# A change to a kernel

A Trainium2 kernel in Tile. Each change is traced through the code before it is run; then its result is given, and at the end why.

## The inputs

The reference program's inputs, by name, type and shape:

~~~text
x: float32 [625, 768]
src: int32 [20625]
dst: int32 [20625]
L0_gnn_W: float32 [768, 768]
L0_gnn_b: float32 [768]
L0_ffn_norm1_w: float32 [768]
L0_ffn_norm3_w: float32 [768]
L0_ffn_gate_w: float32 [8, 768]
L0_ffn_w1: float32 [8, 1024, 768]
L0_ffn_b1: float32 [8, 1024]
L0_ffn_w2: float32 [8, 768, 1024]
L0_ffn_b2: float32 [8, 768]
L0_ffn_w3: float32 [8, 1024, 768]
L0_ffn_b3: float32 [8, 1024]
L0_ffn_fc1_w: float32 [2048, 768]
L0_ffn_fc1_b: float32 [2048]
L0_ffn_fc2_w: float32 [768, 2048]
L0_ffn_fc2_b: float32 [768]
L1_gnn_W_fc: float32 [64, 64]
L1_gnn_attn_l: float32 [12, 64]
L1_gnn_attn_r: float32 [12, 64]
L1_gnn_W_res: float32 [64, 64]
L1_ffn_norm_w: float32 [768]
L1_ffn_router_w: float32 [8, 768]
L1_ffn_gate_w: float32 [8, 1536, 768]
L1_ffn_up_w: float32 [8, 1536, 768]
L1_ffn_down_w: float32 [8, 768, 1536]
~~~

## The kernel

This version passes the check below. Parts that the changes do not touch are left out, as marked.

~~~python
import numpy as np
import concourse.bass as bass
import concourse.tile as tile
from concourse import mybir
from concourse.bass import ds
from concourse.masks import make_identity
F32 = mybir.dt.float32
F16 = mybir.dt.float16
BF16 = mybir.dt.bfloat16
I32 = mybir.dt.int32
U32 = mybir.dt.uint32
AF = mybir.ActivationFunctionType
OP = mybir.AluOpType
AX = mybir.AxisListType
PSUM = bass.MemoryType.PSUM
ENG = mybir.EngineType
P = 128
N = 625
T = 5
NT = T * P
D = 768
C6 = D // P
HF = D // 2
H = 12
DH = 64
NE = 8
EDGES = 20625
ECH = 162
SLACK = 8
WS = 256.0
IWS = 1.0 / WS
RT8 = 8.0 ** 0.5
CAPS = [256, 192, 176, 160, 152, 152, 136, 128]
SLOTS = sum(CAPS)
BASES = [sum(CAPS[:r]) for r in range(NE)]
OVF0 = 4096.0
ROWS = NT + P
def blocks_of(caps):
    out = []
    for r, cap in enumerate(caps):
        out.append([(o, min(P, cap - o)) for o in range(0, cap, P)])
    return out
class Kern:
    def __init__(self, tc, A, caps=None, slack=SLACK):
        self.tc, self.nc, self.A = tc, tc.nc, A
        self.caps = list(caps or CAPS)
        self.bases = [sum(self.caps[:r]) for r in range(NE)]
        self.slots = sum(self.caps)
        self.blocks = blocks_of(self.caps)
        self.block_ids, n = [], 0
        for b in self.blocks:
            self.block_ids.append(list(range(n, n + len(b))))
            n += len(b)
        self.nb = n
        self.slack = slack
    def bcast(self, ap, shape, axis):
        for a in sorted(axis if isinstance(axis, (list, tuple)) else [axis]):
            ap = ap.unsqueeze(a)
        return ap.to_broadcast(shape)
    def rsqrt(self, pool, v, n):
        nc = self.nc
        sh = pool.tile([P, n], I32, name="rq_i")
        nc.vector.tensor_scalar(sh, v.bitcast(I32), 1, None, op0=OP.logical_shift_right)
        y = pool.tile([P, n], I32, name="rq_y")
        nc.vector.tensor_scalar(y, sh, -1.0, float(0x5F3759DF), op0=OP.mult, op1=OP.add)
        cur = y.bitcast(F32)
        for _ in range(4):
            a = pool.tile([P, n], F32, name="rq_a")
            nc.vector.tensor_tensor(a, cur, cur, op=OP.mult)
            b = pool.tile([P, n], F32, name="rq_b")
            nc.vector.scalar_tensor_tensor(b, a, -0.5, v, op0=OP.mult, op1=OP.mult)
            nxt = pool.tile([P, n], F32, name="rq_c")
            nc.vector.scalar_tensor_tensor(nxt, b, 1.5, cur, op0=OP.add, op1=OP.mult)
            cur = nxt
        return cur
    def stats(self, pool, x, mv):
        nc = self.nc
        st = pool.tile([P, 2, 6], F32, name="bn")
        for i in range(2):
            nc.vector.bn_stats(st[:, i, :], x[:, i * HF:(i + 1) * HF])
        nc.vector.bn_aggr(mv, st)
    def split_w(self, st, h, l):
        nc = self.nc
        nc.scalar.activation(h, st, AF.Copy, scale=WS)
        nc.vector.scalar_tensor_tensor(l, st, WS, h, op0=OP.mult, op1=OP.subtract)
    def to_T(self, ps, tag, x, t, th, tl):
        nc = self.nc
        for g in range(2):
            pt = ps.tile([P, 512], F32, name=tag)
            for c in range(3):
                k = 3 * g + c
                nc.tensor.transpose(pt[:, c * P:(c + 1) * P], x[:, k * P:(k + 1) * P], self.idf)
            v = pt[:, :3 * P].rearrange("p (c n) -> p c n", c=3)
            hh = th[:, 3 * g:3 * g + 3, t * P:(t + 1) * P]
            nc.scalar.activation(hh, v, AF.Copy)
            nc.vector.tensor_tensor(tl[:, 3 * g:3 * g + 3, t * P:(t + 1) * P], v, hh, op=OP.subtract)
    def row(self, name, i):
        a = self.A["rows"]
        t = self.rows.tile([P, D], F32, name="row")
        self.nc.sync.dma_start(t, a[i:i + 1, :].to_broadcast([P, D]))
        return t
    def consts(self, pool):
        nc = self.nc
        self.idf = pool.tile([P, P], F32, name="idf")
        make_identity(nc, self.idf)
        self.idh = pool.tile([P, P], F16, name="idh")
        nc.vector.tensor_copy(self.idh, self.idf)
        w = self.slots + P
        self.iota = pool.tile([P, w], F16, name="iota")
        nc.gpsimd.iota(self.iota, pattern=[[1, w]], base=0, channel_multiplier=0,
                       allow_small_or_imprecise_dtypes=True)
        self.pidx = pool.tile([P, 1], F32, name="pidx")
        nc.gpsimd.iota(self.pidx, pattern=[[0, 1]], base=0, channel_multiplier=1,
                       allow_small_or_imprecise_dtypes=True)
        self.iof = pool.tile([P, P], F32, name="iof")
        nc.gpsimd.iota(self.iof, pattern=[[1, P]], base=0, channel_multiplier=0,
                       allow_small_or_imprecise_dtypes=True)
        self.ones_h = pool.tile([P, P], F16, name="ones_h")
        nc.vector.memset(self.ones_h, 1.0)
        self.ones_f = pool.tile([P, P], F32, name="ones_f")
        nc.vector.memset(self.ones_f, 1.0)
        self.tri = pool.tile([P, P], F16, name="tri")
        nc.vector.tensor_scalar(self.tri, self.iof, self.pidx, None, op0=OP.is_gt)
        self.last = pool.tile([P, 1], F32, name="last")
        nc.vector.tensor_scalar(self.last, self.pidx, float(N - (T - 1) * P), None, op0=OP.is_lt)
        self.dummy = pool.tile([P, 1], F32, name="dummy")
        nc.vector.tensor_scalar(self.dummy, self.pidx, float(NT), None, op0=OP.add)
        self.ndummy = pool.tile([P, 1], F32, name="ndummy")
        nc.vector.tensor_scalar(self.ndummy, self.dummy, -1.0, None, op0=OP.mult)
        self.lt8 = pool.tile([P, NE, NE], F32, name="lt8")
        for e in range(NE):
            nc.vector.tensor_scalar(self.lt8[:, e, :], self.iof[:, :NE], float(e), None, op0=OP.is_lt)
        self.capt = pool.tile([P, 2, NE], F32, name="capt")
# ... lines 134 to 136 left out
        self.step = pool.tile([P, T], F32, name="step")
        for j in range(T):
            nc.vector.memset(self.step[:, j:j + 1], float(P * j))
    def gnn0(self):
        tc, nc, A = self.tc, self.nc, self.A
        X = self.X
        with tc.tile_pool(name="g0", bufs=1) as g0, \
                tc.tile_pool(name="g0s", bufs=2) as sm, \
                tc.tile_pool(name="g0p", bufs=2, space=PSUM) as ps:
            C = g0.tile([P, T, NT], F32, name="C")
            e_i = g0.tile([P, 2, ECH], I32, name="e_i")
# ... lines 148 to 150 left out
            e_f = g0.tile([P, 2, ECH], F32, name="e_f")
            nc.vector.tensor_copy(e_f, e_i)
            wst = []
            for j in range(3):
                w = self.wst.tile([P, 2 * D], F32, name="wst")
# ... lines 156 to 158 left out
            mv = g0.tile([P, T, 2], F32, name="mv")
            for t in range(T):
                self.stats(sm, X[:, t, :], mv[:, t, :])
            ve = g0.tile([P, T], F32, name="ve")
            nc.vector.tensor_scalar(ve, mv[:, :, 1], 1e-5, None, op0=OP.add)
            r0 = self.rsqrt(sm, ve, T)
            xTh = g0.tile([P, C6, NT], F16, name="xTh")
            xTl = g0.tile([P, C6, NT], F16, name="xTl")
            for t in range(T):
                xl = sm.tile([P, D], F32, name="xl")
# ... lines 169 to 171 left out
            Wh = g0.tile([P, C6, D], F16, name="Wh")
            Wl = g0.tile([P, C6, D], F16, name="Wl")
# ... lines 174 to 176 left out
            hf = g0.tile([P, T, D], F32, name="hf")
            for t in range(T):
                for g in range(2):
                    ph = ps.tile([P, 512], F32, name="tp")
# ... lines 181 to 188 left out
            deg = g0.tile([P, T], F32, name="deg")
# ... lines 190 to 198 left out
            for k in range(ECH):
                os_ = sm.tile([P, NT], F16, name="os", bufs=4)
                nc.vector.tensor_scalar(os_, self.iota[:, :NT], e_f[:, 0, k:k + 1], None, op0=OP.is_equal)
                for t in range(spans[k][0], spans[k][1] + 1):
                    od = sm.tile([P, P], F16, name="od", bufs=4)
                    nc.vector.tensor_scalar(od, self.iota[:, t * P:(t + 1) * P], e_f[:, 1, k:k + 1], None,
                                            op0=OP.is_equal)
                    if k == first[t]:
                        pc[t] = ps.tile([P, 2, 512], F32, name="pc")
# ... lines 208 to 213 left out
            dsum = g0.tile([P, 1], F32, name="dsum")
            nc.vector.tensor_reduce(dsum, deg, axis=AX.X, op=OP.add)
            pt = ps.tile([P, 512], F32, name="tp")
            nc.tensor.matmul(pt[:, :1], self.ones_f, dsum, start=True, stop=True)
            miss = g0.tile([P, 1], F32, name="miss")
            nc.vector.tensor_scalar(miss, pt[:, :1], float(EDGES), float(ECH), op0=OP.not_equal, op1=OP.mult)
            miss_i = g0.tile([P, 1], I32, name="miss_i")
# ... lines 221 to 223 left out
            with tc.If(todo > 0):
                nc.vector.memset(C, 0.0)
                nc.vector.memset(deg, 0.0)
                with tc.For_i(0, todo, 1) as k:
                    os_ = sm.tile([P, NT], F16, name="os", bufs=4)
                    nc.vector.tensor_scalar(os_, self.iota[:, :NT], e_f[:, 0, ds(k, 1)], None, op0=OP.is_equal)
                    for t in range(T):
                        od = sm.tile([P, P], F16, name="od", bufs=4)
                        nc.vector.tensor_scalar(od, self.iota[:, t * P:(t + 1) * P], e_f[:, 1, ds(k, 1)], None,
                                                op0=OP.is_equal)
                        pcg = ps.tile([P, 2, 512], F32, name="pc")
# ... lines 235 to 242 left out
            CTh = g0.tile([P, T, NT], F16, name="CTh")
            CTl = g0.tile([P, T, NT], F16, name="CTl")
            for s in range(T):
                for g in range(2):
                    nn = 3 if g == 0 else 2
                    pt = ps.tile([P, 512], F32, name="tp")
# ... lines 249 to 254 left out
            dg1 = g0.tile([P, T], F32, name="dg1")
            nc.vector.tensor_scalar(dg1, deg, 1.0, None, op0=OP.add)
            dinv = self.rsqrt(sm, dg1, T)
            gh = g0.tile([P, T, D], F16, name="gh")
            gl = g0.tile([P, T, D], F16, name="gl")
# ... lines 260 to 264 left out
            for t in range(T):
                po = ps.tile([P, 2, 512], F32, name="pc")
# ... lines 267 to 271 left out
                for i, (lhs, rhs, s) in enumerate(todo_mm):
                    for g in range(2):
                        nc.tensor.matmul(po[:, g, :HF], lhs, rhs[:, s, g * HF:(g + 1) * HF],
                                         start=i == 0, stop=i == len(todo_mm) - 1)
                xv = X[:, t, :].rearrange("p (g n) -> p g n", g=2)
                nc.vector.scalar_tensor_tensor(xv, po[:, :, :HF], dinv[:, t:t + 1], xv,
                                               op0=OP.mult, op1=OP.add)
    def attention(self, xfT):
        tc, nc, A = self.tc, self.nc, self.A
        X = self.X
        xTh, xTl = xfT
        w1n = self.row("norm1", 1)
        w3n = self.row("norm3", 2)
        with tc.tile_pool(name="at", bufs=1) as at, \
                tc.tile_pool(name="ats", bufs=2) as sm, \
                tc.tile_pool(name="atp", bufs=2, space=PSUM) as ps:
            mv = at.tile([P, T, 2], F32, name="mv")
            for t in range(T):
                self.stats(sm, X[:, t, :], mv[:, t, :])
            ve = at.tile([P, T], F32, name="ve")
            nc.vector.tensor_scalar(ve, mv[:, :, 1], 1e-5, None, op0=OP.add)
            r1 = self.rsqrt(sm, ve, T)
            v2 = at.tile([P, T], F32, name="v2")
            nc.vector.tensor_tensor(v2, r1, r1, op=OP.mult)
            nc.vector.tensor_tensor(v2, v2, mv[:, :, 1], op=OP.mult)
            nc.vector.tensor_scalar(v2, v2, 1e-5, None, op0=OP.add)
            r2 = self.rsqrt(sm, v2, T)
            r2s = at.tile([P, T], F32, name="r2s")
            nc.vector.tensor_scalar(r2s, r2, 1.0 / RT8, None, op0=OP.mult)
            XL = at.tile([P, T, D], F32, name="XL")
            nat = at.tile([P, T, H, 3 * DH], F16, name="nat")
            KA = at.tile([P, H, NT], F16, name="KA")
            KB = at.tile([P, H, NT], F16, name="KB")
            for t in range(T):
                nc.vector.tensor_scalar(XL[:, t, :], X[:, t, :], mv[:, t, 0:1], r1[:, t:t + 1],
                                        op0=OP.subtract, op1=OP.mult)
                xn = sm.tile([P, D], F32, name="xn")
                nc.vector.scalar_tensor_tensor(xn, XL[:, t, :], r2s[:, t:t + 1], w1n, op0=OP.mult, op1=OP.mult)
                xv = xn.rearrange("p (h d) -> p h d", h=H)
                nc.scalar.activation(nat[:, t, :, :DH], xv, AF.Copy)
                nc.vector.tensor_tensor(nat[:, t, :, DH:2 * DH], xv, nat[:, t, :, :DH], op=OP.subtract)
                nc.gpsimd.tensor_copy(nat[:, t, :, 2 * DH:], nat[:, t, :, :DH])
                for o, K in ((0, KA), (DH, KB)):
                    for g in range(3):
                        pt = ps.tile([P, 4, 2 * P], F16, name="pt")
                        for j in range(4):
                            nc.tensor.transpose(pt[:, j, :P], nat[:, t, 4 * g + j, o:o + P], self.idh)
                        dst = K[:, 4 * g:4 * g + 4, t * P:(t + 1) * P]
                        if o == 0:
                            nc.scalar.activation(dst, pt[:, :, :P], AF.Copy)
                        else:
                            nc.vector.tensor_copy(dst, pt[:, :, :P])
            ssq = at.tile([P, T], F32, name="ssq")
            for t in range(T):
                tb = slice(t * P, (t + 1) * P)
                acc = ps.tile([P, H, DH], F32, name="acc", bufs=1)
                den = sm.tile([P, H], F32, name="den")
                for h in range(H):
                    s = ps.tile([P, 1024], F32, name="s")
                    for a, b in ((0, 512), (512, N)):
                        nc.tensor.matmul(s[:, a:b], KA[:, h, tb], KA[:, h, a:b], start=True, stop=False)
                        nc.tensor.matmul(s[:, a:b], KB[:, h, tb], KA[:, h, a:b], start=False, stop=True)
                    nm = sm.tile([P, 1], F32, name="nm", bufs=4)
                    nc.vector.tensor_reduce(nm, s[:, :N], axis=AX.X, op=OP.max, negate=True)
                    pr = sm.tile([P, N], F32, name="pr", bufs=3)
                    nc.scalar.activation(pr, s[:, :N], AF.Exp, bias=nm, accum_out=den[:, h:h + 1])
                    PTh = sm.tile([P, T, P], F16, name="PTh", bufs=3)
                    PTl = sm.tile([P, T, P], F16, name="PTl", bufs=3)
                    for g in range(2):
                        ks = (0, 1, 2) if g == 0 else (3, 4)
                        pt = ps.tile([P, 4, P], F32, name="pt")
                        for j, k in enumerate(ks):
                            n = min(P, N - k * P)
                            nc.tensor.transpose(pt[:n, j, :], pr[:, k * P:k * P + n], self.idf)
                        for lo, m, n in ((0, 3, P),) if g == 0 else ((3, 1, P), (4, 1, N - 4 * P)):
                            src = pt[:n, lo - 3 * g:lo - 3 * g + m, :]
                            nc.scalar.activation(PTh[:n, lo:lo + m, :], src, AF.Copy)
                            nc.vector.tensor_tensor(PTl[:n, lo:lo + m, :], src, PTh[:n, lo:lo + m, :],
                                                    op=OP.subtract)
                    for k in range(T):
                        n = min(P, N - k * P)
                        vh, vl = nat[:n, k, h, :DH], nat[:n, k, h, DH:2 * DH]
                        o = acc[:, h, :]
                        nc.tensor.matmul(o, PTh[:n, k, :], vh, start=k == 0, stop=False)
                        nc.tensor.matmul(o, PTh[:n, k, :], vl, start=False, stop=False)
                        nc.tensor.matmul(o, PTl[:n, k, :], vh, start=False, stop=k == T - 1)
                rd = sm.tile([P, H], F32, name="rd")
                nc.vector.reciprocal(rd, den)
                nc.vector.tensor_scalar(rd, rd, RT8, None, op0=OP.mult)
                for h in range(H):
                    hs = slice(h * DH, (h + 1) * DH)
                    nc.vector.scalar_tensor_tensor(XL[:, t, hs], acc[:, h, :], rd[:, h:h + 1], XL[:, t, hs],
                                                   op0=OP.mult, op1=OP.add)
                nc.gpsimd.tensor_tensor(X[:, t, :], X[:, t, :], XL[:, t, :], op=OP.add)
                junk = sm.tile([P, D], F32, name="junk")
                nc.scalar.activation(junk, XL[:, t, :], AF.Square, accum_out=ssq[:, t:t + 1])
                self.normed(sm, ps, "pt", XL[:, t, :], ssq[:, t:t + 1], 1e-5, w3n, t, xTh, xTl)
    def normed(self, sm, ps, tag, x, ssq, eps, wrow, t, xTh, xTl):
        nc = self.nc
        ms = sm.tile([P, 1], F32, name="ms")
        nc.vector.tensor_scalar(ms, ssq, 1.0 / D, eps, op0=OP.mult, op1=OP.add)
        r = self.rsqrt(sm, ms, 1)
        xf = sm.tile([P, D], F32, name="xf")
        nc.vector.scalar_tensor_tensor(xf, x, r[:, 0:1], wrow, op0=OP.mult, op1=OP.mult)
        nc.gpsimd.dma_start(self.xf_d[t * P:(t + 1) * P, :], xf)
        self.to_T(ps, tag, xf, t, xTh, xTl)
    def route(self, key, sm, xfT, ps):
        tc, nc, A = self.tc, self.nc, self.A
        xTh, xTl = xfT
        R = {}
        big = self.rt
        def tl(shape, dt=F32, name="x"):
            return big.tile(shape, dt, name="rt_" + name)
        gst = tl([P, C6, NE], F32, "gst")
        nc.sync.dma_start(gst, A["gate_" + key])
        gw = tl([P, C6, 2, NE], F16, "gw")
        nc.scalar.activation(gw[:, :, 0, :], gst, AF.Copy, scale=WS)
        nc.vector.scalar_tensor_tensor(gw[:, :, 1, :], gst, WS, gw[:, :, 0, :], op0=OP.mult, op1=OP.subtract)
        lg = tl([P, T, NE], F32, "lg")
        pl = ps.tile([P, T, 2, NE], F32, name="xt")
# ... lines 392 to 399 left out
        nc.vector.tensor_reduce(mx, lg, axis=AX.X, op=OP.max)
# ... lines 401 to 404 left out
        nc.vector.tensor_reduce(sm_, pe, axis=AX.X, op=OP.add)
# ... lines 406 to 426 left out
        pp = ps.tile([P, T + 1, NE], F32, name="xt")
# ... lines 428 to 440 left out
        nc.vector.tensor_reduce(rank, cube, axis=AX.X, op=OP.add)
# ... lines 442 to 452 left out
        nc.vector.tensor_reduce(order, cube2, axis=AX.X, op=OP.add)
# ... lines 454 to 463 left out
        nc.vector.tensor_reduce(nblk, steps, axis=AX.X, op=OP.add)
        nc.vector.tensor_tensor(cube, self.lt8, self.bcast(nblk, [P, NE, NE], 1), op=OP.mult)
        ovb = tl([P, NE], F32, "ovb")
        nc.vector.tensor_reduce(ovb, cube, axis=AX.X, op=OP.add)
        ovt = tl([P, 1], F32, "ovt")
        nc.vector.tensor_reduce(ovt, nblk, axis=AX.X, op=OP.add)
# ... lines 470 to 473 left out
        nc.vector.tensor_scalar(diff, ovb, float(P), OVF0, op0=OP.mult, op1=OP.add)
        nc.vector.tensor_tensor(diff, diff, capE, op=OP.subtract)
        nc.vector.tensor_tensor(diff, diff, baseE, op=OP.subtract)
        slot = tl([P, T, NE], F32, "slot")
# ... lines 478 to 481 left out
        nc.vector.tensor_tensor(slot, slot, ge, op=OP.add)
# ... lines 483 to 505 left out
        pi = ps.tile([P, self.nb, 6], F32, name="xt")
        for i, (k, t) in enumerate([(k, t) for k in range(2) for t in range(T)]):
            selb = big.tile([P, self.slots + P], BF16, name="rt_selb", bufs=1)
# ... lines 509 to 533 left out
    def x_of(self, R, suf, blocks, ids, cap):
        nc, ps = self.nc, self.eps
        xh = self.xp.tile([P, C6, max(self.caps)], F16, name="xh")
        xl = self.xp.tile([P, C6, max(self.caps)], F16, name="xl")
        for (o, n), b in zip(blocks, ids):
            xg = self.xp.tile([P, D], F32, name="xg")
# ... lines 540 to 542 left out
            for g in range(2):
                pt = ps.tile([P, 3, P], F32, name="xt")
# ... lines 545 to 551 left out
    def weights(self, src, n):
        st = self.wst.tile([P, 2 * D], F32, name="wst")
        h = self.whl.tile([P, 2 * D], F16, name="wh")
        l = self.whl.tile([P, 2 * D], F16, name="wl")
        self.nc.sync.dma_start(st[:, :n], src)
        self.split_w(st[:, :n], h[:, :n], l[:, :n])
        return h, l
    def stage1(self, key, e, x, cap):
        nc, A, ps = self.nc, self.A, self.eps
        xh, xl = x
        w13, nf = A["w13_" + key], {"0": 8, "1": 12}[key]
        bt = None
        if key == "0":
            bt = self.ex.tile([P, 22], F32, name="bt")
            nc.sync.dma_start(bt, A["bias_0"][ds(e, 1)].rearrange("o p n -> (o p) n"))
            nc.vector.tensor_scalar(bt[:, 8:16], bt[:, 8:16], WS, None, op0=OP.mult)
        hh = self.ex.tile([P, 12, max(self.caps)], F16, name="hh")
        hl = self.ex.tile([P, 12, max(self.caps)], F16, name="hl")
        for f in range(nf):
            wh, wl = self.weights(w13[ds(e, 1), f].rearrange("o p n -> (o p) n"), 2 * D)
            pa = ps.tile([P, 2, 256], F32, name="ag")
# ... lines 573 to 579 left out
            si = self.ex.tile([P, max(self.caps)], F32, name="si", bufs=3)
            hp = self.ex.tile([P, max(self.caps)], F32, name="hp", bufs=3)
# ... lines 582 to 592 left out
    def stage2(self, key, e, h, cap):
        nc, A, ps = self.nc, self.A, self.eps
        hh, hl, bt = h
        nf = {"0": 8, "1": 12}[key]
        yT = self.ex.tile([P, C6, max(self.caps)], F32, name="yT")
        for d in range(C6):
            wh, wl = self.weights(A["w2_" + key][ds(e, 1), d].rearrange("o p n -> (o p) n"), nf * P)
            py = ps.tile([P, 2, 256], F32, name="ag")
# ... lines 601 to 612 left out
    def put_y(self, R, suf, yT, blocks, ids):
        nc, ps = self.nc, self.eps
        for (o, n), b in zip(blocks, ids):
            pt = ps.tile([P, 8, P], F32, name="big")
            for c in range(C6):
                nc.tensor.transpose(pt[:n, c, :], yT[:, c, o:o + n], self.idf)
            yr = self.ex.tile([P, D], F32, name="yr", bufs=3)
            nc.scalar.activation(yr[:n, :], pt[:n, :C6, :].rearrange("p c n -> p (c n)"), AF.Copy,
                                 scale=R["ws" + suf][:n, b:b + 1])
            nc.gpsimd.indirect_dma_start(
                out=self.acc_d, out_offset=bass.IndirectOffsetOnAxis(ap=R["si" + suf][:n, b:b + 1], axis=0),
                in_=yr[:n, :], in_offset=None, compute_op=OP.add)
    def experts(self, key, R, acc_d):
        tc, nc, A = self.tc, self.nc, self.A
        self.acc_d = acc_d
        regs = [nc.values_load(R["order_i"][0:1, r:r + 1], engines=[ENG.SP], min_val=0, max_val=NE - 1,
                               skip_runtime_bounds_check_because="ranks are a permutation of the experts")
                for r in range(NE)]
        x = self.x_of(R, "", self.blocks[0], self.block_ids[0], self.caps[0])
        for r in range(NE):
            h = self.stage1(key, regs[r], x, self.caps[r])
            if r + 1 < NE:
                x = self.x_of(R, "", self.blocks[r + 1], self.block_ids[r + 1], self.caps[r + 1])
            yT = self.stage2(key, regs[r], h, self.caps[r])
            self.put_y(R, "", yT, self.blocks[r], self.block_ids[r])
        big = self.rt
        def tl(shape, dt=F32, name="x"):
            return big.tile(shape, dt, name="rt_" + name)
        ctr = tl([P, 1], F32, "ctr")
        nc.vector.memset(ctr, 0.0)
        n_ov = nc.values_load(R["ovt_i"][0:1, 0:1], min_val=0, max_val=24,
                              skip_runtime_bounds_check_because="a count of blocks of tokens")
        with tc.For_i(0, n_ov, 1) as _:
            a = tl([P, NE], F32, "oa")
            nc.vector.tensor_tensor(a, ctr.to_broadcast([P, NE]), R["ovb"], op=OP.is_ge)
            b = tl([P, NE], F32, "ob")
            nc.vector.tensor_tensor(b, R["ovb"], R["nblk"], op=OP.add)
            nc.vector.tensor_tensor(b, ctr.to_broadcast([P, NE]), b, op=OP.is_lt)
            nc.vector.tensor_tensor(a, a, b, op=OP.mult)
            nc.vector.tensor_tensor(a, a, self.iof[:, :NE], op=OP.mult)
            e_f = tl([P, 1], F32, "oe")
            nc.vector.tensor_reduce(e_f, a, axis=AX.X, op=OP.add)
            e_i = tl([P, 1], I32, "oei")
            nc.vector.tensor_copy(e_i, e_f)
            e = nc.values_load(e_i[0:1, 0:1], engines=[ENG.SP], min_val=0, max_val=NE - 1,
                               skip_runtime_bounds_check_because="an expert's number")
            off = tl([P, 1], F32, "oo")
            nc.vector.tensor_scalar(off, ctr, -float(P), -OVF0, op0=OP.mult, op1=OP.add)
            rel = tl([P, 2, T], F32, "orel")
            nc.vector.tensor_scalar(rel, R["sk"], off, None, op0=OP.add)
            so = tl([P, 2, T, P], BF16, "osel")
            for k in range(2):
                for t in range(T):
                    nc.vector.tensor_scalar(so[:, k, t, :], self.iota[:, :P], rel[:, k, t:t + 1], None,
                                            op0=OP.is_equal)
            pi = self.eps.tile([P, 1, 6], F32, name="xt")
            for i, (k, t) in enumerate([(k, t) for k in range(2) for t in range(T)]):
                nc.tensor.matmul(pi[:, 0, :], so[:, k, t, :], R["info"][:, k, t, :], start=i == 0, stop=i == 2 * T - 1)
            self.slot_info(tl, R, pi, 1, "o")
            xo = self.x_of(R, "o", [(0, P)], [0], P)
            ho = self.stage1(key, e, xo, P)
            yo = self.stage2(key, e, ho, P)
            self.put_y(R, "o", yo, [(0, P)], [0])
            nc.vector.tensor_scalar(ctr, ctr, 1.0, None, op0=OP.add)
    def shared(self, sm, xfT, acc_d):
        tc, nc, A, ps = self.tc, self.nc, self.A, self.eps
        X = self.X
        xTh, xTl = xfT
        with tc.tile_pool(name="sh", bufs=1) as sh, tc.tile_pool(name="shs", bufs=2) as ss:
            fb = sh.tile([P, 16], F32, name="fb")
            nc.sync.dma_start(fb, A["fc1_b"])
            b2 = self.row("fc2_b", 3)
            F2h = sh.tile([P, 16, D], F16, name="F2h")
            F2l = sh.tile([P, 16, D], F16, name="F2l")
            zh = sh.tile([P, 16, NT], F16, name="zh")
            zl = sh.tile([P, 16, NT], F16, name="zl")
            half = NT // 2
            for f2 in range(8):
                wh, wl = self.weights(A["fc1"][f2], 2 * D)
                for j in range(2):
                    f = 2 * f2 + j
                    pz = ps.tile([P, 1024], F32, name="big")
# ... lines 695 to 702 left out
                    zf = ss.tile([P, NT], F32, name="zf", bufs=1)
# ... lines 704 to 708 left out
                st = self.wst.tile([P, 2 * D], F32, name="wst")
# ... lines 710 to 712 left out
            for t in range(T):
                tb = slice(t * P, (t + 1) * P)
                po = ps.tile([P, 1024], F32, name="big")
# ... lines 716 to 723 left out
                xb = ss.tile([P, D], F32, name="xb", bufs=1)
# ... lines 725 to 729 left out
    def layer0_ffn(self):
        tc, nc = self.tc, self.nc
        with tc.tile_pool(name="l0", bufs=1) as l0:
            self.xf_d = tc.dram_tile([NT, D], F32, name="xf0_d")
            acc_d = tc.dram_tile([ROWS, D], F32, name="acc_d")
            with tc.tile_pool(name="zz", bufs=1) as zp:
                zz = zp.tile([P, D], F32, name="zz")
                nc.vector.memset(zz, 0.0)
                nc.gpsimd.dma_start(acc_d[NT:, :], zz)
            with tc.tile_pool(name="xfT", bufs=1) as xp:
                xTh = xp.tile([P, C6, NT], F16, name="xTh")
                xTl = xp.tile([P, C6, NT], F16, name="xTl")
                self.attention((xTh, xTl))
                self.dump("xf", self.xf_d)
                with tc.tile_pool(name="rt0", bufs=1) as self.rt, \
                        tc.tile_pool(name="xp0", bufs=2) as self.xp, \
                        tc.tile_pool(name="ps0", bufs=2, space=PSUM) as self.eps:
                    R = self.route("0", None, (xTh, xTl), self.eps)
                    self.shared(None, (xTh, xTl), acc_d)
                    with tc.tile_pool(name="ex0", bufs=2) as self.ex:
                        self.experts("0", R, acc_d)
            for t in range(T):
                nc.sync.dma_start(self.X[:, t, :], acc_d[t * P:(t + 1) * P, :])
    def dump(self, name, src):
        if name in self.A:
            self.nc.sync.dma_start(self.A[name], src)
    def dump_tok(self, name, X):
        if name in self.A:
            for t in range(T):
                self.nc.sync.dma_start(self.A[name][t * P:(t + 1) * P, :], X[:, t, :])
    def gnn1(self):
        tc, nc, A = self.tc, self.nc, self.A
        X = self.X
        with tc.tile_pool(name="g1", bufs=1) as g1, \
                tc.tile_pool(name="g1s", bufs=2) as sm, \
                tc.tile_pool(name="g1p", bufs=2, space=PSUM) as ps:
            C = g1.tile([P, T, NT], F32, name="C")
            nc.sync.dma_start(C, self.C_d)
            gw_ = tc.tile_pool(name="g1w", bufs=1)
            gw = gw_.__enter__()
            BD = gw.tile([P, C6, 260], F32, name="BD")
            wf = g1.tile([DH, 2, DH], F32, name="wf")
            att = g1.tile([DH, 2 * H], F32, name="att")
# ... lines 773 to 776 left out
            wt = g1.tile([P, 2, DH], F32, name="wt")
            for i in range(2):
                nc.sync.dma_start(wt[i * DH:(i + 1) * DH, :, :], A["wt"])
            pw = ps.tile([P, 512], F32, name="pt")
# ... lines 781 to 788 left out
            Bh = gw.tile([P, C6, 260], F16, name="Bh")
            Bl = gw.tile([P, C6, 260], F16, name="Bl")
            nc.scalar.activation(Bh, BD, AF.Copy, scale=WS)
            nc.vector.scalar_tensor_tensor(Bl, BD, WS, Bh, op0=OP.mult, op1=OP.subtract)
            MK = g1.tile([P, T, NT], BF16, name="MK")
            nc.vector.tensor_scalar(MK, C, 0.0, -1e30, op0=OP.is_equal, op1=OP.mult)
            mv = g1.tile([P, T, 2], F32, name="mv")
            xTh = gw.tile([P, C6, NT], F16, name="xTh")
            xTl = gw.tile([P, C6, NT], F16, name="xTl")
            FTP = g1.tile([P, T, H * (DH + 1) + P], F32, name="FTP")
            RES = g1.tile([P, T, D], F32, name="RES")
            a12 = g1.tile([P, T, 2, H], F32, name="a12")
            nc.vector.memset(FTP[:, :, H * (DH + 1):], 0.0)
            def fv(t):
                return FTP[:, t, :H * (DH + 1)].rearrange("p (h d) -> p h d", h=H)
            for t in range(T):
                self.stats(sm, X[:, t, :], mv[:, t, :])
                ve = sm.tile([P, 1], F32, name="ve")
                nc.vector.tensor_scalar(ve, mv[:, t, 1:2], 1e-5, None, op0=OP.add)
                r = self.rsqrt(sm, ve, 1)
                xl = sm.tile([P, D], F32, name="xl")
# ... lines 810 to 812 left out
                for c in range(C6):
                    pf = ps.tile([P, 512], F32, name="pf")
# ... lines 815 to 823 left out
            gb_, gt_ = tc.tile_pool(name="g1b", bufs=1), tc.tile_pool(name="g1t", bufs=2)
            gb, gt = gb_.__enter__(), gt_.__enter__()
            a1T = g1.tile([H, NT], F32, name="a1T")
            for g in range(2):
                pt = ps.tile([P, 512], F32, name="pt")
# ... lines 829 to 832 left out
            amx = g1.tile([H, 1], F32, name="amx")
            nc.vector.tensor_reduce(amx, a1T, axis=AX.X, op=OP.max)
            sel = gb.tile([H, H, P], F32, name="sel")
            nc.vector.tensor_copy(sel, self.bcast(self.idf[:H, :H], [H, H, P], 2))
            am = g1.tile([H, H], F32, name="am")
            nc.vector.tensor_scalar(am, self.idf[:H, :H], amx, None, op0=OP.mult)
            pm = ps.tile([P, 512], F32, name="pt")
            nc.tensor.matmul(pm[:, :H], self.ones_f[:H, :], am, start=True, stop=True)
            amb = g1.tile([P, H], F32, name="amb")
            nc.vector.tensor_copy(amb, pm[:, :H])
            p2 = g1.tile([P, T, H], F32, name="p2")
# ... lines 844 to 849 left out
            AR = gb.tile([P, H, NT], F32, name="AR")
            amax = g1.tile([P, T, H], F32, name="amax")
            kk = g1.tile([P, T, H], F32, name="kk")
            bi = g1.tile([P, T, H], F32, name="bi")
            ek = g1.tile([P, T, H], F32, name="ek")
            half = NT // 2
            for h in range(H):
                for g in range(2):
                    pt = ps.tile([P, 512], F32, name="pt")
# ... lines 859 to 861 left out
                for t in range(T):
                    junk = gt.tile([P, NT], F32, name="junk")
# ... lines 864 to 870 left out
            for t in range(T):
                for h in range(H):
                    ex = gt.tile([P, NT], F32, name="ex", bufs=3)
                    nc.scalar.activation(ex, AR[:, h, :], AF.Exp, scale=0.8, bias=bi[:, t, h:h + 1])
                    em = gt.tile([P, NT], F32, name="em", bufs=3)
                    nc.vector.scalar_tensor_tensor(em, ex, ek[:, t, h:h + 1], C[:, t, :], op0=OP.max, op1=OP.mult)
                    eT = gt.tile([P, T, P], F32, name="eT", bufs=3)
                    for g in range(2):
                        ss = (0, 1, 2) if g == 0 else (3, 4)
                        pt = ps.tile([P, 512], F32, name="pt")
# ... lines 881 to 884 left out
                    if h % 4 == 0:
                        pa = ps.tile([P, 4, P], F32, name="pa")
# ... lines 887 to 889 left out
                    rd = sm.tile([P, 1], F32, name="rd", bufs=4)
# ... lines 891 to 898 left out
    def layer1_ffn(self):
        tc, nc, A = self.tc, self.nc, self.A
        X = self.X
        out = A["out"]
        with tc.tile_pool(name="l1", bufs=1) as l1:
            self.xf_d = tc.dram_tile([NT, D], F32, name="xf1_d")
            zz = l1.tile([P, D], F32, name="zz")
# ... lines 906 to 908 left out
            with tc.tile_pool(name="xfT1", bufs=1) as xp:
                xTh = xp.tile([P, C6, NT], F16, name="xTh")
                xTl = xp.tile([P, C6, NT], F16, name="xTl")
                with tc.tile_pool(name="rt1", bufs=1) as self.rt, \
                        tc.tile_pool(name="ex1", bufs=2) as self.ex, \
                        tc.tile_pool(name="xp1", bufs=2) as self.xp, \
                        tc.tile_pool(name="ps1", bufs=2, space=PSUM) as self.eps:
                    with tc.tile_pool(name="l1s", bufs=2) as sm:
                        mv = l1.tile([P, T, 2], F32, name="mv")
                        for t in range(T):
                            self.stats(sm, X[:, t, :], mv[:, t, :])
                            ve = sm.tile([P, 1], F32, name="ve")
                            nc.vector.tensor_scalar(ve, mv[:, t, 1:2], 1e-5, None, op0=OP.add)
                            r = self.rsqrt(sm, ve, 1)
                            xl = sm.tile([P, D], F32, name="xl")
                            nc.vector.tensor_scalar(xl, X[:, t, :], mv[:, t, 0:1], r[:, 0:1],
                                                    op0=OP.subtract, op1=OP.mult)
                            nc.gpsimd.tensor_tensor(X[:, t, :], X[:, t, :], xl, op=OP.add)
                            nc.gpsimd.dma_start(out[t * P:(t + 1) * P, :], X[:, t, :])
                            ssq = sm.tile([P, 1], F32, name="ssq")
                            junk = sm.tile([P, D], F32, name="junk")
                            nc.scalar.activation(junk, xl, AF.Square, accum_out=ssq)
                            self.normed(sm, self.eps, "xt", xl, ssq, 1e-6, wn, t, xTh, xTl)
                    R = self.route("1", None, (xTh, xTl), self.eps)
                    self.experts("1", R, out)
    def body(self, stop=None):
        tc, nc = self.tc, self.nc
        with tc.tile_pool(name="const", bufs=1) as cp, \
                tc.tile_pool(name="rows", bufs=2) as self.rows, \
                tc.tile_pool(name="wst", bufs=3) as self.wst, \
                tc.tile_pool(name="whl", bufs=4) as self.whl:
            self.consts(cp)
            self.X = cp.tile([P, T, D], F32, name="X")
            self.C_d = tc.dram_tile([P, T, NT], F32, name="C_d")
            self.gnn0()
            self.dump_tok("x1", self.X)
            if stop == "gnn0":
                return
            self.layer0_ffn()
            self.dump_tok("x2", self.X)
            if stop == "l0":
                return
            self.gnn1()
            self.dump_tok("x3", self.X)
            if stop == "gnn1":
                return
            self.layer1_ffn()
# ... lines 956 to 986 left out
def kernel(**inputs):
    import concourse.bacc as bacc
    from concourse.bass_utils import run_bass_kernel_spmd
    arrays = layout({k: np.asarray(v) for k, v in inputs.items()})
    nc = bacc.Bacc("TRN2", target_bir_lowering=False, num_devices=1)
    A = {n: nc.dram_tensor(n, a.shape, mybir.dt.from_np(a.dtype), kind="ExternalInput").ap()
         for n, a in arrays.items()}
    A["out"] = nc.dram_tensor("out", (ROWS, D), F32, kind="ExternalOutput").ap()
    with tile.TileContext(nc) as tc:
        Kern(tc, A).body()
    r = run_bass_kernel_spmd(nc, [arrays], core_ids=[0])
    return r.results[0]["out"][:N]
~~~

## The check

Each version is built for the chip and then run in the instruction-level simulator with its race detector on. The run must end, and the outputs must be finite and agree with the reference within bounds. A version can fail by a data race, a semaphore race, a deadlock, NaN or inf, wrong values, a read of memory that it has not written, or a refusal by the build. The simulator fills memory that was never written with NaN and refuses most reads of bytes that still belong to an earlier tile. Tile gives a tile its slot at its first write; tiles of one tag take their slots in the order in which the code first writes them, while other ready work may be reordered; a deadlock over slots is found when the kernel is built. The race detector takes semaphore waits and drains, with what follows from them, as order. Queue order serves between TensorE's matmuls and transposes, except in the row-tile case below; on another engine it does not order a compute instruction's write after an earlier compute instruction's read, whatever the distance. It also counts as data races, when nothing orders them, two engines on one PSUM bank and 32-partition quadrant, reads included; two matmuls from different row tiles of one tiling mode into one bank and quadrant; and two Pool instructions in which different Q7 cores both read or both write the same 16 partitions, the cores being counted from each operand's start partition. A wait on an engine's compute instruction covers its earlier compute instructions. Most reads of SBUF or PSUM bytes last written under another tensor's name are refused, padding included.

## Change 1, to the kernel above

~~~diff
--- before.py
+++ after.py
@@ -64,12 +64,12 @@
         y = pool.tile([P, n], I32, name="rq_y")
         nc.vector.tensor_scalar(y, sh, -1.0, float(0x5F3759DF), op0=OP.mult, op1=OP.add)
         cur = y.bitcast(F32)
-        for _ in range(4):
-            a = pool.tile([P, n], F32, name="rq_a")
+        for i in range(3):
+            a = pool.tile([P, n], F32, name=f"rq_a{i}")
             nc.vector.tensor_tensor(a, cur, cur, op=OP.mult)
-            b = pool.tile([P, n], F32, name="rq_b")
+            b = pool.tile([P, n], F32, name=f"rq_b{i}")
             nc.vector.scalar_tensor_tensor(b, a, -0.5, v, op0=OP.mult, op1=OP.mult)
-            nxt = pool.tile([P, n], F32, name="rq_c")
+            nxt = pool.tile([P, n], F32, name=f"rq_c{i}")
             nc.vector.scalar_tensor_tensor(nxt, b, 1.5, cur, op0=OP.add, op1=OP.mult)
             cur = nxt
         return cur
@@ -288,29 +288,27 @@
             mv = at.tile([P, T, 2], F32, name="mv")
             for t in range(T):
                 self.stats(sm, X[:, t, :], mv[:, t, :])
-            ve = at.tile([P, T], F32, name="ve")
-            nc.vector.tensor_scalar(ve, mv[:, :, 1], 1e-5, None, op0=OP.add)
-            r1 = self.rsqrt(sm, ve, T)
-            v2 = at.tile([P, T], F32, name="v2")
-            nc.vector.tensor_tensor(v2, r1, r1, op=OP.mult)
-            nc.vector.tensor_tensor(v2, v2, mv[:, :, 1], op=OP.mult)
-            nc.vector.tensor_scalar(v2, v2, 1e-5, None, op0=OP.add)
-            r2 = self.rsqrt(sm, v2, T)
-            r2s = at.tile([P, T], F32, name="r2s")
-            nc.vector.tensor_scalar(r2s, r2, 1.0 / RT8, None, op0=OP.mult)
+            ve = at.tile([P, 2, T], F32, name="ve")
+            nc.vector.tensor_scalar(ve[:, 0, :], mv[:, :, 1], 1e-5, None, op0=OP.add)
+            nc.vector.tensor_scalar(ve[:, 1, :], mv[:, :, 1], 8.0 * (1.0 + 1e-5), 8.0 * 1e-10,
+                                    op0=OP.mult, op1=OP.add)
+            rr = self.rsqrt(at, ve.rearrange("p a t -> p (a t)"), 2 * T)
+            r1, r2 = rr[:, :T], rr[:, T:]
             XL = at.tile([P, T, D], F32, name="XL")
             nat = at.tile([P, T, H, 3 * DH], F16, name="nat")
             KA = at.tile([P, H, NT], F16, name="KA")
             KB = at.tile([P, H, NT], F16, name="KB")
-            for t in range(T):
-                nc.vector.tensor_scalar(XL[:, t, :], X[:, t, :], mv[:, t, 0:1], r1[:, t:t + 1],
+            pr3 = at.tile([P, 3, NT], F32, name="pr3")
+            nc.gpsimd.memset(pr3[:, :, N:], 0.0)
+            for t in range(T):
+                xn = sm.tile([P, D], F32, name="xn")
+                nc.vector.tensor_scalar(xn, X[:, t, :], mv[:, t, 0:1], r2[:, t:t + 1],
                                         op0=OP.subtract, op1=OP.mult)
-                xn = sm.tile([P, D], F32, name="xn")
-                nc.vector.scalar_tensor_tensor(xn, XL[:, t, :], r2s[:, t:t + 1], w1n, op0=OP.mult, op1=OP.mult)
+                nc.vector.tensor_tensor(xn, xn, w1n, op=OP.mult)
                 xv = xn.rearrange("p (h d) -> p h d", h=H)
                 nc.scalar.activation(nat[:, t, :, :DH], xv, AF.Copy)
                 nc.vector.tensor_tensor(nat[:, t, :, DH:2 * DH], xv, nat[:, t, :, :DH], op=OP.subtract)
-                nc.gpsimd.tensor_copy(nat[:, t, :, 2 * DH:], nat[:, t, :, :DH])
+                nc.scalar.activation(nat[:, t, :, 2 * DH:], xv, AF.Copy)
                 for o, K in ((0, KA), (DH, KB)):
                     for g in range(3):
                         pt = ps.tile([P, 4, 2 * P], F16, name="pt")
@@ -321,52 +319,74 @@
                             nc.scalar.activation(dst, pt[:, :, :P], AF.Copy)
                         else:
                             nc.vector.tensor_copy(dst, pt[:, :, :P])
+            for t in range(T):
+                nc.vector.tensor_scalar(XL[:, t, :], X[:, t, :], mv[:, t, 0:1], r1[:, t:t + 1],
+                                        op0=OP.subtract, op1=OP.mult)
             ssq = at.tile([P, T], F32, name="ssq")
-            for t in range(T):
+            units = [(t, h) for t in range(T) for h in range(H)]
+            st = {}
+            def scores(i):
+                t, h = units[i]
                 tb = slice(t * P, (t + 1) * P)
-                acc = ps.tile([P, H, DH], F32, name="acc", bufs=1)
-                den = sm.tile([P, H], F32, name="den")
-                for h in range(H):
-                    s = ps.tile([P, 1024], F32, name="s")
-                    for a, b in ((0, 512), (512, N)):
-                        nc.tensor.matmul(s[:, a:b], KA[:, h, tb], KA[:, h, a:b], start=True, stop=False)
-                        nc.tensor.matmul(s[:, a:b], KB[:, h, tb], KA[:, h, a:b], start=False, stop=True)
-                    nm = sm.tile([P, 1], F32, name="nm", bufs=4)
-                    nc.vector.tensor_reduce(nm, s[:, :N], axis=AX.X, op=OP.max, negate=True)
-                    pr = sm.tile([P, N], F32, name="pr", bufs=3)
-                    nc.scalar.activation(pr, s[:, :N], AF.Exp, bias=nm, accum_out=den[:, h:h + 1])
-                    PTh = sm.tile([P, T, P], F16, name="PTh", bufs=3)
-                    PTl = sm.tile([P, T, P], F16, name="PTl", bufs=3)
-                    for g in range(2):
-                        ks = (0, 1, 2) if g == 0 else (3, 4)
-                        pt = ps.tile([P, 4, P], F32, name="pt")
-                        for j, k in enumerate(ks):
-                            n = min(P, N - k * P)
-                            nc.tensor.transpose(pt[:n, j, :], pr[:, k * P:k * P + n], self.idf)
-                        for lo, m, n in ((0, 3, P),) if g == 0 else ((3, 1, P), (4, 1, N - 4 * P)):
-                            src = pt[:n, lo - 3 * g:lo - 3 * g + m, :]
-                            nc.scalar.activation(PTh[:n, lo:lo + m, :], src, AF.Copy)
-                            nc.vector.tensor_tensor(PTl[:n, lo:lo + m, :], src, PTh[:n, lo:lo + m, :],
-                                                    op=OP.subtract)
-                    for k in range(T):
-                        n = min(P, N - k * P)
-                        vh, vl = nat[:n, k, h, :DH], nat[:n, k, h, DH:2 * DH]
-                        o = acc[:, h, :]
-                        nc.tensor.matmul(o, PTh[:n, k, :], vh, start=k == 0, stop=False)
-                        nc.tensor.matmul(o, PTh[:n, k, :], vl, start=False, stop=False)
-                        nc.tensor.matmul(o, PTl[:n, k, :], vh, start=False, stop=k == T - 1)
-                rd = sm.tile([P, H], F32, name="rd")
-                nc.vector.reciprocal(rd, den)
-                nc.vector.tensor_scalar(rd, rd, RT8, None, op0=OP.mult)
-                for h in range(H):
-                    hs = slice(h * DH, (h + 1) * DH)
-                    nc.vector.scalar_tensor_tensor(XL[:, t, hs], acc[:, h, :], rd[:, h:h + 1], XL[:, t, hs],
-                                                   op0=OP.mult, op1=OP.add)
-                nc.gpsimd.tensor_tensor(X[:, t, :], X[:, t, :], XL[:, t, :], op=OP.add)
-                junk = sm.tile([P, D], F32, name="junk")
-                nc.scalar.activation(junk, XL[:, t, :], AF.Square, accum_out=ssq[:, t:t + 1])
-                self.normed(sm, ps, "pt", XL[:, t, :], ssq[:, t:t + 1], 1e-5, w3n, t, xTh, xTl)
-    def normed(self, sm, ps, tag, x, ssq, eps, wrow, t, xTh, xTl):
+                s = ps.tile([P, 1024], F32, name="s")
+                for a, b in ((0, 512), (512, N)):
+                    nc.tensor.matmul(s[:, a:b], KA[:, h, tb], KA[:, h, a:b], start=True, stop=False)
+                    nc.tensor.matmul(s[:, a:b], KB[:, h, tb], KA[:, h, a:b], start=False, stop=True)
+                nm = sm.tile([P, 1], F32, name="nm", bufs=4)
+                nc.vector.tensor_reduce(nm, s[:, :N], axis=AX.X, op=OP.max, negate=True)
+                if h == 0:
+                    st["den", t] = sm.tile([P, H], F32, name="den")
+                pr = pr3[:, i % 3, :]
+                nc.scalar.activation(pr[:, :N], s[:, :N], AF.Exp, bias=nm, accum_out=st["den", t][:, h:h + 1])
+            def flip(i):
+                pr = pr3[:, i % 3, :]
+                PTh = sm.tile([P, T, P], F16, name="PTh", bufs=3)
+                PTl = sm.tile([P, T, P], F16, name="PTl", bufs=3)
+                for lo, m in ((0, 3), (3, 2)):
+                    pt = ps.tile([P, 4, P], F32, name="pt")
+                    for j in range(m):
+                        nc.tensor.transpose(pt[:, j, :], pr[:, (lo + j) * P:(lo + j + 1) * P], self.idf)
+                    nc.scalar.activation(PTh[:, lo:lo + m, :], pt[:, :m, :], AF.Copy)
+                    nc.vector.tensor_tensor(PTl[:, lo:lo + m, :], pt[:, :m, :], PTh[:, lo:lo + m, :],
+                                            op=OP.subtract)
+                st["pt", i] = PTh, PTl
+            def mix(i):
+                t, h = units[i]
+                PTh, PTl = st.pop(("pt", i))
+                if h % 4 == 0:
+                    st["acc"] = ps.tile([P, 4, DH], F32, name="acc")
+                o = st["acc"][:, h % 4, :]
+                for k in range(T):
+                    vh, vl = nat[:, k, h, :DH], nat[:, k, h, DH:2 * DH]
+                    nc.tensor.matmul(o, PTh[:, k, :], vh, start=k == 0, stop=False)
+                    nc.tensor.matmul(o, PTh[:, k, :], vl, start=False, stop=False)
+                    nc.tensor.matmul(o, PTl[:, k, :], vh, start=False, stop=k == T - 1)
+                if h % 4 == 3:
+                    rd = sm.tile([P, 4], F32, name="rd")
+                    nc.vector.reciprocal(rd, st["den", t][:, h - 3:h + 1])
+                    nc.vector.tensor_scalar(rd, rd, RT8, None, op0=OP.mult)
+                    for g in range(4):
+                        hs = slice((h - 3 + g) * DH, (h - 2 + g) * DH)
+                        nc.vector.scalar_tensor_tensor(XL[:, t, hs], st["acc"][:, g, :], rd[:, g:g + 1],
+                                                       XL[:, t, hs], op0=OP.mult, op1=OP.add)
+                if h == H - 1:
+                    junk = sm.tile([P, D], F32, name="junk", bufs=1)
+                    nc.scalar.activation(junk, XL[:, t, :], AF.Square, accum_out=ssq[:, t:t + 1])
+                    st["xf", t] = self.normed(sm, XL[:, t, :], ssq[:, t:t + 1], 1e-5, w3n, t)
+                    nc.gpsimd.tensor_tensor(X[:, t, :], X[:, t, :], XL[:, t, :], op=OP.add)
+            n = len(units)
+            for i in range(n + 6):
+                if i < n:
+                    scores(i)
+                if 0 <= i - 1 < n:
+                    flip(i - 1)
+                if 0 <= i - 2 < n:
+                    mix(i - 2)
+                j = i - 6
+                if j >= 0 and units[j][1] == H - 1:
+                    t = units[j][0]
+                    self.to_T(ps, "pt", st.pop(("xf", t)), t, xTh, xTl)
+    def normed(self, sm, x, ssq, eps, wrow, t):
         nc = self.nc
         ms = sm.tile([P, 1], F32, name="ms")
         nc.vector.tensor_scalar(ms, ssq, 1.0 / D, eps, op0=OP.mult, op1=OP.add)
@@ -374,7 +394,7 @@
         xf = sm.tile([P, D], F32, name="xf")
         nc.vector.scalar_tensor_tensor(xf, x, r[:, 0:1], wrow, op0=OP.mult, op1=OP.mult)
         nc.gpsimd.dma_start(self.xf_d[t * P:(t + 1) * P, :], xf)
-        self.to_T(ps, tag, xf, t, xTh, xTl)
+        return xf
     def route(self, key, sm, xfT, ps):
         tc, nc, A = self.tc, self.nc, self.A
         xTh, xTl = xfT
@@ -928,7 +948,8 @@
                             ssq = sm.tile([P, 1], F32, name="ssq")
                             junk = sm.tile([P, D], F32, name="junk")
                             nc.scalar.activation(junk, xl, AF.Square, accum_out=ssq)
-                            self.normed(sm, self.eps, "xt", xl, ssq, 1e-6, wn, t, xTh, xTl)
+                            xf = self.normed(sm, xl, ssq, 1e-6, wn, t)
+                            self.to_T(self.eps, "xt", xf, t, xTh, xTl)
                     R = self.route("1", None, (xTh, xTl), self.eps)
                     self.experts("1", R, out)
     def body(self, stop=None):
~~~

### Trace

1. Hunks in the diff's order.
- `rsqrt`: four Newton steps become three; tags `rq_a`, `rq_b`, `rq_c` become `rq_a0..2`, `rq_b0..2`, `rq_c0..2`.
- attention, statistics: `ve` becomes [P, 2, T]; one `rsqrt` in pool `at` gives `r1` and `r2`; `v2` and `r2s` go.
- attention, projection loop: `xn` comes straight from X; the third part of `nat` moves from Pool to ScalarE; `pr3` [P, 3, 640] is added with a Pool memset of columns 625..639; `XL` gets its own loop.
- attention, main loop: split into `scores`, `flip`, `mix`, and a delayed `to_T`; `acc` becomes [P, 4, DH] with 2 slots; `junk` gets 1.
- `normed`: loses `ps`, `tag`, `xTh`, `xTl` and returns `xf`; the layer 1 caller calls `to_T` itself.

2. Newton accuracy. Are three steps enough? The seed error is about 3.4e-2. One step gives 1.5·e² ≈ 1.75e-3, the next ≈ 4.6e-6, the third ≈ 3e-11, below fp32 rounding. The seed's integer arithmetic in fp32 has a granularity of 128 near 1.6e9, which is a negligible mantissa change. The fourth step added nothing.

3. Lifetime of the result. In gnn0 `r0` takes `rq_c2` slot 0 and `dinv` takes slot 1, with 2 slots in `sm`. In attention `rsqrt(at, ..., 2 * T)` is called once in a one-slot pool. Would a single slot be claimed twice in that call? No: `name=f"rq_c{i}"` gives each trip its own tag, so `cur` and `nxt` are different buffers. `rr` then stays live through the `XL` loop with no other claimant. `normed` calls `rsqrt(sm, ms, 1)`, whose result is used at once.

4. Algebra of `r2`. Old: r1² = 1/(v+e), v2 = v/(v+e)+e, and the factor on x−m was r1·r2/√8. Its square is 1/(8·(v + e·v + e²)). New: `8.0 * (1.0 + 1e-5)` times v plus `8.0 * 1e-10`, with e = 1e-5. These are equal. `ve.rearrange("p a t -> p (a t)")` is contiguous, so columns 0..4 are `r1` and 5..9 are `r2`; both halves are written before the shift reads them.

5. `nat` and K. The third part is the ScalarE fp16 rounding of `xv`, the same input and rounding as the first part. For o=0 the transposed rows are hi;lo, and for o=64 lo;hi, so KAᵀKA + KBᵀKA still gives all four products. ScalarE may read SBUF and write fp16 there. The in-place `tensor_tensor(xn, xn, w1n)` is an elementwise pass over identical addresses. X is still unmodified when the later `XL` loop reads it, because its update sits in `mix`.

6. Padding columns of `pr3`. Does `flip` read bytes nobody wrote? For lo=3, j=1 it reads columns 512..639. `scores` writes `pr[:, :N]`, columns 0..624; 625..639 come from `nc.gpsimd.memset(pr3[:, :, N:], 0.0)`, for all three slices and under the same tile name. The two writers touch disjoint bytes, and nothing later rewrites the tail. Closed.

7. Padding keys in `mix`. At k=4 all 128 partitions contract: `PTh[113:128, 4, :]` is transposed zeros, hence 0. Zero times `nat[113:128, 4, ...]` is harmless only if that is finite. The loading of X is left out. But gnn0's printed product `rhs[:, s, g * HF:(g + 1) * HF]` contracts over full partitions, with `todo_mm` left out, and its result is added to every `xv`. A non-finite padding row would already enter as a bad feature row there. Attention also normalizes, transposes and forms queries for these rows in both versions. With a zero row, `r2` ≤ 1/√(8e-10) ≈ 35355 multiplies 0; otherwise normalization bounds the row to about √768/√8 ≈ 10 before the weight. It stays finite in fp16.

8. PSUM total. `s`: 4 KiB, 2 banks, 2 slots = 4. `pt`: all three shapes are 2 KiB, 2 slots = 2. `acc`: 1 KiB padded to one bank, 2 slots = 2. The total is 8 of 8; the old `acc` used 3 KiB = 2 banks in one slot, also giving 8.

9. Accumulation bits. Four heads share a bank, and each head's k=0 matmul has `start=True`. The Trainium skill (PSUM) says that such a matmul clears bits over the bank but not data. Head 1's clear therefore keeps head 0's finished sums, provided head 0's last matmul came first. `mix` writes heads wholly in sequence, and head h+1's `PTh` copies stand behind head h's in `flip`. Same-bank TensorE writes in one tile keep queue order, and all operands are full-height, so no row tiles differ. After h%4==3 VectorE reads all four columns, then a fresh slot starts. Bank sharing by VectorE and TensorE is avoided because the next group's matmuls go to the other bank.

10. First trips of the pipeline. i=0: scores(0) writes slice 0 and the first `den`. i=1: scores(1), flip(0). i=2: scores(2), flip(1), mix(0), which makes `acc`. i=3: Exp rewrites slice 0, and flip(0)'s five transposes read it; Tile tracks this read-before-write on the tile and emits the wait. That read was issued two trips earlier and waits on nothing from trip 3, so there is no cycle.

11. Middle trip i=13. scores(13) is t=1, h=1 and uses `den` 1. mix(11) is t=0, h=11 and reads `den` 0 columns 8..11. Two `den` slots suffice; `den` 2 begins at i=24. `PTh` has at most two live tiles against 3 slots. mix(11) updates heads 8..11: `hs` runs 512..575 up to 704..767, which matches `h - 3 + g`. Then come Square, `normed`, and the X update.

12. Does the delayed `xf` outlive its slot? It is made at i=12t+13, read by `to_T` at i=12t+17, and the next one appears at 12t+25: one live, two slots. Last trips: `range(n + 6)` ends at i=65, j=59, which is t=4, h=11, so the final `to_T` is issued. mix(59) runs at i=61. No `st` key is missed, and `to_T`'s `pt` tiles are consumed inside it.

13. Engine legality and moved waits. Pool touches only SBUF: `pr3`, X, XL and the `xf` DMA. Its X/XL and memset operands start at partition 0, so each Q7 core keeps its own partitions. The X update now follows `normed`, yet both only read the final XL. `normed`'s new arguments match both callers, and layer 1 uses `self.eps`, "xt" as before.

14. Space. The six added small tags are tiny; in attention `junk` loses 3 KiB and `pr3` costs 7680 bytes against 7500 for the old `pr`. The Vector pointer scalars `r2[:, t:t + 1]` and `rd[:, g:g + 1]` are fp32 [P, 1]; `r2[:, t:t + 1]` is paired with `mv[:, t, 0:1]`, also fp32.

15. Weighing. No fault was met. The riskiest new access is the full-width transpose of `pr3` with the 128-row contraction; `memset(pr3[:, :, N:], 0.0)` closes the unwritten read and zeroes the weights. What remains is unseen builder behaviour and rounding changes near routing ties. The forecast is that the version passes.

Verdict before the run: it passes the check (chance of passing: 88 in 100).

### Result

The version passed the check.

## Why change 1 passed

A near version deadlocked:

~~~text
DeadlockException: Deadlock detected!
Tile row_5096 (needed by I-5097, InstDMACopy from kernel.py::100) is waiting for a slot of tag 'row' (without tag= or offset=, a tile's tag is its name) of pool 'rows' (bufs=2); all of that tag's slots are held by row_1926, row_1928.
Tile wst_5378 (needed by I-5381, InstDMACopy from kernel.py::576) is waiting for a slot of tag 'wst' (without tag= or offset=, a tile's tag is its name) of pool 'wst' (bufs=3); all of that tag's slots are held by wst_5190, wst_5282, wst_5374.
[cut]
~~~

From that version to this one:

~~~diff
--- before.py
+++ after.py
@@ -65,10 +65,10 @@
         nc.vector.tensor_scalar(y, sh, -1.0, float(0x5F3759DF), op0=OP.mult, op1=OP.add)
         cur = y.bitcast(F32)
-        for _ in range(3):
-            a = pool.tile([P, n], F32, name="rq_a")
+        for i in range(3):
+            a = pool.tile([P, n], F32, name=f"rq_a{i}")
             nc.vector.tensor_tensor(a, cur, cur, op=OP.mult)
-            b = pool.tile([P, n], F32, name="rq_b")
+            b = pool.tile([P, n], F32, name=f"rq_b{i}")
             nc.vector.scalar_tensor_tensor(b, a, -0.5, v, op0=OP.mult, op1=OP.mult)
-            nxt = pool.tile([P, n], F32, name="rq_c")
+            nxt = pool.tile([P, n], F32, name=f"rq_c{i}")
             nc.vector.scalar_tensor_tensor(nxt, b, 1.5, cur, op0=OP.add, op1=OP.mult)
             cur = nxt
~~~

The place most easily broken is the one `rsqrt` call moved from `sm` (2 slots) to `at`, opened with `bufs=1`: `rr = self.rsqrt(at, ve.rearrange("p a t -> p (a t)"), 2 * T)`.

Each trip writes `nxt` while reading `cur`, which from the second trip on is the previous `nxt`. With the shared name `rq_c` and one slot, the second trip's write needs the slot that its own operand `cur` still holds. That cycle cannot end. `name=f"rq_c{i}"` gives the three trips three tags, so each has its own slot.

The two versions differ only in these names. The printed message does not name `rq_c`. It names `row` with both slots held and `wst` with three held, and is cut. Likely these are followers: attention's `w1n` and `w3n` hold `row` because `xn` and `normed` cannot run without `r1` and `r2`, so the next `row` load and the later weight loads wait.

In the kernel before change 1, every printed `rsqrt` call used a 2-slot pool, so `nxt` and `cur` alternated even over four trips.

The deciding rule is that tiles of one tag share `bufs` slots and a slot frees only after the last access to its tile, here a read. It comes from the check's slot rule and the code, and the message's slot wording agrees. The near version was stopped at build, so no program reached a chip.

The trace in hindsight. Step 3 decided it: it asked whether one slot of `at` would be claimed twice in the call and closed that with `name=f"rq_c{i}"`, the line the near version lacks. It did not spell out the cycle in which the writer of `nxt` also reads `cur`.

The recounted figures hold: 8 PSUM banks, 7680 against 7500 bytes, six added tags, `xf` made at 12t+13 and used at 12t+17, last trip i=65. Step 7 rests partly on left-out lines for the loading of X and for `todo_mm`. The pass settles, for the simulator, the doubts over finite padding rows, accuracy with three Newton steps and the delayed `to_T`.

To carry over. When a helper that carries a value through a loop is moved to a pool with one slot, check whether the new tile shares a tag with the tile its first writer still reads; distinct names per trip or a second slot remove that cycle.
